# A change to a kernel

A Trainium2 kernel in raw Bass. Each change is traced through the code before it is run; then its result is given, and at the end why.

## The inputs

From the reference program:

~~~python
kernel_name = 'mk_xattn_seq_d1_seqx_r2_0a49e6'
~~~

The reference program's inputs, by name, type and shape:

~~~text
x: float32 [8, 1024, 512]
ctx_1024: float32 [8, 64, 512]
L0_xattn_wq: float32 [512, 512]
L0_xattn_wk: float32 [512, 512]
L0_xattn_wv: float32 [512, 512]
L0_xattn_bq: float32 [512]
L0_xattn_bk: float32 [512]
L0_xattn_bv: float32 [512]
L0_xattn_wo: float32 [512, 512]
L0_xattn_bo: float32 [512]
L0_xattn_ln1_g: float32 [512]
L0_xattn_ln1_b: float32 [512]
L0_xattn_ln2_g: float32 [512]
L0_xattn_ln2_b: float32 [512]
L0_xattn_w1: float32 [512, 2048]
L0_xattn_b1: float32 [2048]
L0_xattn_w2: float32 [2048, 512]
L0_xattn_b2: float32 [512]
~~~

## The kernel

This version passes the check below. Parts that the changes do not touch are left out, as marked.

~~~python
from contextlib import ExitStack
import numpy as np
import concourse.bass as bass
from concourse import mybir
F32 = mybir.dt.float32
F16 = mybir.dt.float16
BF16 = mybir.dt.bfloat16
I32 = mybir.dt.int32
ALU = mybir.AluOpType
ACT = mybir.ActivationFunctionType
AX_X = mybir.AxisListType.X
AX_XY = mybir.AxisListType.XY
P = 128
D = 512
KT = D // P
HEADS = 16
HD = D // HEADS
GH = P // HD
BATCH = 8
SQ = 1024
SC = 64
NCTX = BATCH * SC
FF = 2048
NJ = FF // P
CHUNK = 512
TT = CHUNK // P
HALF = CHUNK // 2
NCHUNK = BATCH * SQ // CHUNK
# ... lines 29 to 31 left out
TINY = 1e-18
# ... lines 33 to 37 left out
PLAN = {
# ... lines 39 to 44 left out
    23: [("V", 0), ("V", 1)], 24: [("V", 2), ("V", 3)],
    25: [("O", 0), ("O", 1), ("G", 0), ("O", 2), ("G", 1), ("D", 0), ("O", 3), ("G", 2), ("D", 1),
         ("G", 3), ("D", 2), ("D", 3)],
    27: [("N", 0), ("N", 1), ("N", 2), ("N", 3)],
# ... lines 49 to 71 stand in the diff
    eng.wait_ge(sem, value)
def cross_attention_block(nc, x, context, wq, wk, wv, bq, bk, bv, wo, bo,
# ... lines 74 to 77 left out
    with ExitStack() as ctx:
        def sb(name, shape, dt):
            return ctx.enter_context(nc.sbuf_tensor(name, shape, dt))
        def sem(name):
            return ctx.enter_context(nc.semaphore(name))
        wq_hi, wq_lo = (sb(n, [P, KT, D], F16) for n in ("wq_hi", "wq_lo"))
        wo_hi, wo_lo = (sb(n, [P, KT, D], F16) for n in ("wo_hi", "wo_lo"))
        PIECE = KT * D
        N1, N2 = FF // D, NJ // KT
# ... lines 87 to 91 left out
        w1_raw = [w2_all[:, :].bitcast(F32)[:, n * PIECE:(n + 1) * PIECE].rearrange("p (k n) -> p k n", k=KT)
                  for n in range(N1)]
        early = [w1_all[:, n * PIECE:(n + 1) * PIECE].rearrange("p (k n) -> p k n", k=KT) for n in range(6)]
        wk_hi, wk_lo, wv_hi, wv_lo, ctxT_hi, ctxT_lo = early
        early_f32 = w1_all[:, 6 * PIECE:].bitcast(F32)
        bv_row = early_f32[:, 0:D]
# ... lines 98 to 109 left out
        q_full = [carve(CHUNK) for _ in range(2)]
# ... lines 111 to 129 left out
        ctx_raw, wk_raw, wv_raw, wq_raw, wo_raw = (raw(raw_at, n) for n in range(5))
        unused = arena[:, gelu_at + PIECE:gelu_at + PIECE + PIECE // 2].bitcast(BF16)
# ... lines 132 to 136 left out
        aT_hi, aT_lo = act_T[:, 0], act_T[:, 1]
        qT_words = sb("qT", [P, 2 * KT * CHUNK], F16)
        qT = qT_words[:, :].rearrange("p (a k n) -> p a k n", a=2, k=KT)
        phl = qT_words[:, :].rearrange("p (t a n) -> p t a n", t=2, a=2)
        qT_hi, qT_lo = qT[:, 0], qT[:, 1]
# ... lines 142 to 148 stand in the diff
        v_sb = sb("v_sb", [P, 2, BATCH, D], F16)
        bo_row = sb("bo_row", [P, D], F32)
        b2_row = sb("b2_row", [P, D], F32)
# ... lines 152 to 154 left out
        W2_ORDER = (2, 3, 0, 1)
        NV = 6 * KT + NJ
        vec_rows = sb("vec_rows", [NV, P], F32)
        cols = sb("cols", [P, NV], F32)
        BQ, BK, G1, B1LN, G2, B2LN, B1F = (KT * n for n in range(7))
        bqp = sb("bqp", [P, KT], F32)
        bkp = sb("bkp", [P, KT], F32)
# ... lines 162 to 181 stand in the diff
        mv = sb("mv", [P, 2 * TT, 2], F32)
        ve = sb("ve", [P, 2 * TT], F32)
# ... lines 184 to 187 left out
        def col(n):
            return scales[:, n:n + 1]
        ff2_ps = ctx.enter_context(nc.psum_tensor("ff2_ps", [P, TT, D], F32))
# ... lines 191 to 200 stand in the diff
        vecs_loaded = sem("vecs_loaded")
        bv_loaded = sem("bv_loaded")
# ... lines 203 to 205 left out
        cols_ps = sem("cols_ps")
        cols_set = sem("cols_set")
# ... lines 208 to 218 stand in the diff
        conv_lo = sem("conv_lo")
        kv_ps = sem("kv_ps")
        wv_scaled = sem("wv_scaled")
        wv_out = sem("wv_out")
        kv_full_set, kv_hi, kv_out = (sem(n) for n in ("kv_full_set", "kv_hi", "kv_out"))
# ... lines 224 to 230 left out
        blk_set = sem("blk_set")
        masked = sem("masked")
        (t_ps, q_ps, s_ps, v_ps, o_ps, h_ps, ff1_done, ff2_done) = (sem(n) for n in (
            "t_ps", "q_ps", "s_ps", "v_ps", "o_ps", "h_ps", "ff1_done", "ff2_done"))
# ... lines 235 to 239 left out
        t_hi, t_lo, q_out, q_hi, q_lo, s_max, s_sub, e_set, s_sum, s_rec, p_norm = (sem(n) for n in (
            "t_hi", "t_lo", "q_out", "q_hi", "q_lo", "s_max", "s_sub", "e_set", "s_sum", "s_rec", "p_norm"))
# ... lines 242 to 249 left out
        CONV_K = convert_pieces(wk_raw, lambda k: col(AK), wk_hi, wk_lo)
        CONV_Q = convert_pieces(wq_raw, lambda k: gs1[:, k:k + 1], wq_hi, wq_lo)
# ... lines 252 to 259 left out
        CONV_FIRST = len(conversions)
        for piece, n in ((convert_w2, 0), (convert_w1, 1), (convert_w1, 2), (convert_w2, 1), (convert_w1, 3),
                         (convert_w2, 2), (convert_w2, 3)):
# ... lines 263 to 270 stand in the diff
                elif position < 7:
                    n = [2 * position - 5, 2 * position - 4]
                else:
                    n = [position + 2]
# ... lines 275 to 292 left out
        def _(sp):
            sp.dma_start(ctx_raw, ctx_rows).then_inc(ctx_loaded, 16)
            sp.dma_start(wk_raw, wk.rearrange("(k p) n -> p k n", p=P)).then_inc(w_loaded[W_K], 16)
            row = 0
            for v in (bq, bk, ln1_g, ln1_b, ln2_g, ln2_b, b1):
# ... lines 298 to 308 stand in the diff
                for q in range(GH):
                    for e in range(2):
                        at = (8 * s + 2 * q + e) * HD
                        sp.dma_start(wo_raw[q * HD:(q + 1) * HD, 2 * s + e], wo[at:at + HD, :]
                                     ).then_inc(w_loaded[W_O], 16)
# ... lines 314 to 321 left out
            def move_values(n, batches):
                even, odd = slice(batches.start, batches.stop, 2), slice(batches.start + 1, batches.stop, 2)
                sp.wait_ge(kv_out, KT + batches.stop // 2)
                for a in range(2):
                    for half in (slice(0, SC), slice(SC, P)):
                        sp.dma_start(v_sb[half, a, odd, :], v_sb[SC:P, a, even, :]).then_inc(v_moved, 16)
# ... lines 328 to 335 stand in the diff
                sp.dma_start_transpose(pT_blocks[t],
                                       prob_halves(c, t).rearrange("p a n -> p (a n)")).then_inc(z_moved[t], 16)
            def load_x(c, t):
                sp.wait_ge(x1_set, 4 * c + t + 1)
                sp.dma_start(x_sb[:, t], x_tiles[4 * c + (TT + t)]).then_inc(x_loaded[t], 16)
            def move_norm(c, n, into, moved):
                t = n % TT
                sp.wait_ge(n_lo, 8 * c + (n - 7))
                sp.sem_inc(moves_begun, 1)
                sp.dma_start_transpose(into[:, :, :, t * P:(t + 1) * P].rearrange("p a k n -> p (a k) n"),
                                       norm_hl[:, t].rearrange("p a n -> p (a n)")).then_inc(moved[t], 16)
            def slot(c, par, attn, ff, batch):
# ... lines 348 to 356 stand in the diff
                        sp.wait_ge(conv_lo, len(conversions))
                    for t in range(TT):
# ... lines 359 to 376 left out
        def _(pool):
# ... lines 378 to 383 left out
                                    base=0, pattern=[[0, HEADS // 2], [-1, SC]], channel_multiplier=1).then_inc(const_set, 1)
            def rstd_of(c, n):
# ... lines 386 to 400 stand in the diff
            def values_low(n):
# ... lines 402 to 410 stand in the diff
                    for a in range(2):
                        keys = kT_sb[:, a, :, bass.ds(batch * SC, SC)]
                        nc.gpsimd.tensor_tensor(
                            kblk[:, a], keys.unsqueeze(2).to_broadcast([P, KT, 2, SC]),
                            mask_k[:, :].unsqueeze(1).unsqueeze(3).to_broadcast([P, KT, 2, SC]),
                            ALU.mult).then_inc(blk_set, 1)
# ... lines 417 to 424 left out
                def normalise(t):
                    pool.wait_ge(s_rec, 4 * c + t + 1)
                    pr = probs[t].rearrange("p (h k) -> p h k", k=SC)
                    nc.gpsimd.tensor_tensor(pr, pr, rsum[:, t, :].unsqueeze(2).to_broadcast([P, HEADS, SC]),
                                            ALU.mult).then_inc(p_norm, 1)
                def add_b2():
                    pool.wait_ge(ln_out, 8 * c)
                    for t in range(TT):
                        nc.gpsimd.tensor_tensor(x1[1 - par][:, t], x1[1 - par][:, t], b2_row[:, :], ALU.add
                                                ).then_inc(x1b_set, 1)
                if not attn:
                    add_b2()
# ... lines 437 to 449 stand in the diff
                else:
                    if batch is not None:
                        pool.wait_ge(v_ps, 4 * c)
                        pool.wait_ge(q_ps, 4 * c + 1)
# ... lines 454 to 467 left out
        def _(act):
# ... lines 469 to 475 stand in the diff
                    if n == conv_w1[piece] - KT and piece >= N1 // 2:
                        act.wait_ge(conv_lo, conv_w2[piece - N1 // 2])
                nc.scalar.activation(hi, src, ACT.Copy, scale=scale).then_inc(conv_hi, 1)
# ... lines 479 to 508 stand in the diff
                    done, into, hi = (t_ps, t_hi, aT_hi) if kind == "T" else (h_ps, h_hi, hT[par][:, 0])
                    act.wait_ge(done, 4 * c + t + 1)
                    nc.scalar.activation(hi[:, :, t * P:(t + 1) * P], bank.rearrange("p (k n) -> p k n", k=KT),
                                         ACT.Copy).then_inc(into, 1)
                elif kind in "GA":
                    ahead, n = (0, TT + t) if kind == "G" else (1, t)
                    if ahead and isinstance(c, int) and c == NCHUNK - 1:
# ... lines 516 to 522 stand in the diff
                    act.wait_ge(q_ps, 4 * c + t + 1)
# ... lines 524 to 531 stand in the diff
                    nc.scalar.activation(probs[t], probs[t], ACT.Exp, scale=col(CE)).then_inc(e_set, 1)
                elif kind == "Z":
                    act.wait_ge(p_norm, 4 * c + t + 1)
                    if t < 2:
                        act.wait_ge(s_ps, 4 * c + TT)
                        wait(act, z_moved[t], 16 * c)
# ... lines 538 to 547 left out
            def values_full(n):
                act.wait_ge(kv_ps, KT + n + 1)
                act.wait_ge(kv_out, KT + n - 1)
                nc.scalar.activation(kv_full[n % 2], ff1_ps[:, n % 2, :], ACT.Copy, scale=col(CV)
                                     ).then_inc(kv_full_set, 1)
# ... lines 553 to 571 stand in the diff
                    if first and 2 * g == BIAS_COLUMNS_AT:
                        bias_rows(1, D, bias_rows_sb)
                    if ff and g < NJ:
# ... lines 575 to 577 left out
                        else:
                            wait(act, g_lo, NJ * c + (-NJ))
                        nc.scalar.activation(gelu_full[g % 2], ff1_ps[:, g % 2, :], ACT.Gelu,
                                             bias=b1p[:, g:g + 1], scale=col(C1)).then_inc(g_full, 1)
                    for position in (2 * g, 2 * g + 1):
# ... lines 583 to 598 stand in the diff
            links = [0]
            def link(ins):
                links[0] += 1
                ins.then_inc(chain, 1)
                dve.wait_ge(chain, links[0])
# ... lines 604 to 608 left out
            for h in range(GH):
                last = nc.vector.memset(mask_k[HD * h:HD * (h + 1), h % 2:h % 2 + 1], 1.0)
# ... lines 611 to 644 left out
            def maximum_rows(n):
                w = widths[n]
                dve.wait_ge(rows_ps[n], 1)
                link(nc.vector.reduce_max(row_max[0:w, n:n + 1], turned[n], AX_X))
                nc.vector.tensor_scalar(on_diagonal[0:w, n, 0:w], ident[0:w, 0:w], row_max[0:w, n:n + 1], None,
                                        ALU.mult).then_inc(diagonal_set[n], 1)
# ... lines 651 to 653 left out
            def absmax(n, src, axis=AX_X, done=None):
                nc.vector.tensor_reduce(maxima[:, n:n + 1], src, axis, ALU.max, apply_absolute_value=True
                                        ).then_inc(done or chain, 1)
                links[0] += done is None
            dve.wait_ge(ctx_loaded, 16)
            absmax(MC, ctx_raw, AX_XY)
            dve.wait_ge(w_loaded[W_K], 16)
            absmax(MK, wk_raw, AX_XY)
            dve.wait_ge(cols_ps, 1)
            nc.vector.tensor_copy(cols[:, :], at_ps[:, 0, 0:NV]).then_inc(cols_set, 1)
# ... lines 664 to 674 stand in the diff
                return power[:, first:(first if last is None else last) + 1]
            def r(first, last=None):
                return inverse[:, first:(first if last is None else last) + 1]
            def gm(first, last=None):
                return gmax[:, first:(first if last is None else last) + 1]
            def sc(first, last=None):
                return scales[:, first:(first if last is None else last) + 1]
            def times(out, *terms):
                src, *rest = terms
                if len(rest) == 1:
                    link(nc.vector.tensor_scalar(out, src, rest[0], None, ALU.mult))
                else:
                    link(nc.vector.tensor_scalar(out, src, rest[0], rest[1], ALU.mult, ALU.mult))
            def powers(first, last):
                link(nc.vector.tensor_scalar(a(first, last).bitcast(I32), bounds(first, last).bitcast(I32),
                                             0x7F800000, None, ALU.bitwise_and))
# ... lines 691 to 706 stand in the diff
                dve.wait_ge(ctx_hi, k + 1)
# ... lines 708 to 715 stand in the diff
            def first_stats(t):
# ... lines 717 to 725 stand in the diff
                times(sc(AQ), r(LQ), 2.0 ** 13)
                times(gs1[:, :], cols[:, G1:G1 + KT], col(AQ))
                times(sc(SQY), r(LBQ), 2.0 ** 14)
# ... lines 729 to 769 stand in the diff
                low(aT_lo[:, :, rows], at_ps[:, t % 2, :].rearrange("p (k n) -> p k n", k=KT), 1.0,
                    aT_hi[:, :, rows], t_lo)
                if t < 2:
                    norm_apply(c, t + 2, x_sb[:, t + 2])
            T_step(0, 0)
            T_step(0, 1)
            for n in range(CONV_K, CONV_Q):
# ... lines 777 to 791 stand in the diff
                        w2_scales()
                for n in conversions_at(c, position):
                    convert(n)
            def slot(c, par, attn, ff, batch):
                last = isinstance(c, int) and c == NCHUNK - 1
                def step(kind, t):
                    bank = at_ps[:, t % 2, :]
# ... lines 799 to 888 left out
        def _(pe):
            def triple(out_ap, pairs):
                last, n = None, 3 * len(pairs)
                i = 0
                for (s_hi, s_lo), (m_hi, m_lo) in pairs:
                    for s, m in ((s_hi, m_hi), (s_hi, m_lo), (s_lo, m_hi)):
                        last = nc.tensor.matmul(out_ap, s, m, start=(i == 0), stop=(i == n - 1))
                        i += 1
                return last
            pe.wait_ge(const_set, 1)
            pe.wait_ge(ctx_loaded, 16)
            for k in range(KT):
                for n in range(KT):
                    last = nc.tensor.transpose(ff2_ps[:, k, n * P:(n + 1) * P], ctx_raw[:, n, k * P:(k + 1) * P],
                                               ident[:, :])
            last.then_inc(ctxT_ps, 1)
            pe.wait_ge(vecs_loaded, 7 * 16)
            nc.tensor.transpose(at_ps[:, 0, 0:NV], vec_rows[:, :], ident[0:NV, 0:NV]).then_inc(cols_ps, 1)
# ... lines 907 to 914 stand in the diff
                nc.tensor.matmul(spread[n], ones[0:widths[n], :], on_diagonal[0:widths[n], n, 0:widths[n]],
                                 start=True, stop=True).then_inc(gmax_ps[n], 1)
            def bias_rows(n, ln_b, weight):
                quarter = P // KT
                for k in range(KT):
                    for m in range(KT):
                        w = weight(k, m)
                        last = nc.tensor.matmul(bias_bank[n][m * quarter:(m + 1) * quarter, 0:w.shape[-1]],
                                                cols[:, ln_b + k:ln_b + k + 1].to_broadcast([P, quarter]), w,
                                                start=(k == 0), stop=(k == KT - 1))
                last.then_inc(bias_rows_ps[n], 1)
            def bias_columns(n, width, rows):
                pe.wait_ge(bias_rows_set[n], 1)
                for b in range(width // P):
                    last = nc.tensor.transpose(bias_cols[n][:, b * P:(b + 1) * P], rows[:, b * P:(b + 1) * P],
                                               ident[:, :])
                last.then_inc(biases_ps[n], 1)
            pe.wait_ge(cols_set, 1)
            maximum_rows(0)
# ... lines 934 to 940 stand in the diff
                                               ident[:, :])
                last.then_inc(done, 1)
            def T_step(c, t):
                pe.wait_ge(ln_out, 8 * c + t + 1)
                if t < 2:
                    wait(pe, h_lo, 4 * c + (t - 1))
# ... lines 947 to 979 stand in the diff
                def step(kind, t):
                    bank = at_ps[:, t % 2, :]
                    rows = slice(t * P, (t + 1) * P)
                    if kind == "T":
# ... lines 984 to 993 stand in the diff
                            pe.wait_ge(q_out, 4 * c + (t - 1))
                        triple(bank, [((wq_hi[:, k, rows], wq_lo[:, k, rows]), (aT_hi[:, k], aT_lo[:, k]))
                                      for k in range(KT)]).then_inc(q_ps, 1)
                    elif kind == "S":
# ... lines 998 to 1005 left out
                        for g in range(KT):
                            for i, (s, a) in enumerate(((0, 0), (0, 1), (1, 0))):
                                for e in range(2):
                                    half = slice(SC * e, SC * (e + 1))
                                    last = nc.tensor.matmul(halves(c, t)[:, e, g * P:(g + 1) * P], qT[half, s, g, rows],
# ... lines 1011 to 1041 left out
                    elif kind == "H":
# ... lines 1043 to 1047 left out
                        transposes(xhat[:, t % 2, :], bank, h_ps)
                old = hT[1 - par]
                for g in range(GROUPS):
# ... lines 1051 to 1060 stand in the diff
                            pe.wait_ge(conv_lo, conv_w1[g // KT])
                        if g == 0 and isinstance(c, int) and c == 1:
# ... lines 1063 to 1070 left out
                        cut = slice(g % KT * P, (g % KT + 1) * P)
# ... lines 1072 to 1119 left out
~~~

## The check

Each version is built for the chip and then run in the instruction-level simulator with its race detector on. The run must end, and the outputs must be finite and agree with the reference within bounds. A version can fail by a data race, a semaphore race, a deadlock, NaN or inf, wrong values, a read of memory that it has not written, or a refusal by the build. The simulator fills memory that was never written with NaN and refuses most reads of bytes that still belong to an earlier tile. The race detector takes semaphore waits and drains, with what follows from them, as order. Queue order serves between TensorE's matmuls and transposes, except in the row-tile case below; on another engine it does not order a compute instruction's write after an earlier compute instruction's read, whatever the distance. It also counts as data races, when nothing orders them, two engines on one PSUM bank and 32-partition quadrant, reads included; two matmuls from different row tiles of one tiling mode into one bank and quadrant; and two Pool instructions in which different Q7 cores both read or both write the same 16 partitions, the cores being counted from each operand's start partition. A wait on an engine's compute instruction covers its earlier compute instructions. Most reads of SBUF or PSUM bytes last written under another tensor's name are refused, padding included.

## Change 1, to the kernel above

~~~diff
--- before.py
+++ after.py
@@ -49,23 +49,26 @@
     29: [("A", 0), ("A", 1), ("C", 0), ("A", 2)], 30: [("C", 1), ("A", 3), ("C", 2)], 31: [("C", 3)],
 }
 PLAN_FIRST = {
-    0: [("Q", 0)], 1: [("Q", 1)], 2: [("Q", 2)], 3: [("Q", 3)],
-    4: [("S", 0)], 5: [("W", 2)], 6: [("S", 1), ("E", 0), ("U", 0)], 7: [("W", 3)],
-    8: [("S", 2), ("E", 1), ("U", 1)], 9: [("S", 3), ("E", 2), ("U", 2)], 10: [("E", 3), ("U", 3)],
-    12: [("Z", 0), ("L", 0)], 13: [("Z", 1), ("L", 1)], 14: [("Z", 2), ("L", 2)], 15: [("Z", 3), ("L", 3)],
-    16: [("V", 0), ("V", 1)], 17: [("V", 2), ("V", 3)],
+    0: [("Q", 0), ("Q", 1)], 2: [("Q", 2)], 3: [("Q", 3)],
+    4: [("S", 0), ("S", 1)], 5: [("E", 0)], 6: [("U", 0), ("S", 2), ("E", 1)],
+    7: [("W", 0), ("X", 0), ("Y", 0), ("U", 1)], 8: [("S", 3), ("E", 2), ("Z", 0), ("L", 0)],
+    9: [("W", 1), ("U", 2), ("E", 3)], 10: [("X", 1), ("U", 3), ("Z", 1), ("L", 1)],
+    11: [("W", 2), ("X", 2)], 12: [("Z", 2), ("L", 2)], 13: [("W", 3), ("Z", 3), ("L", 3)],
+    14: [("Y", 1)], 15: [("Y", 2)], 16: [("X", 3), ("Y", 3)],
+    17: [("V", 0), ("V", 1)], 18: [("V", 2), ("V", 3)],
     19: [("O", 0)], 20: [("O", 1)], 21: [("O", 2)], 22: [("O", 3)],
     23: [("H", 0)], 24: [("H", 1)], 25: [("H", 2)], 26: [("H", 3)],
     27: [("N", 0), ("N", 1)], 28: [("N", 2), ("N", 3)],
     29: [("A", 0), ("A", 1), ("C", 0), ("A", 2)], 30: [("C", 1), ("A", 3), ("C", 2)], 31: [("C", 3)],
 }
-W1_SUMS_AT = (0, 1, 2)
-W2_SUMS_AT = (3, 4, 20, 21)
+W1_SUMS_AT = (0, 2, 4, 6)
+W2_SUMS_AT = (19, 20, 21, 22)
 BIAS_ROWS_AT, BIAS_COLUMNS_AT = 10, 12
-SCALES_AT = 14
-REDUCE_AT = {2: (12, 14), 3: (24, 26)}
-CONV_FROM = 15
-W2_SCALES_AT = 26
+FF_BIAS_AT, SCALES_AT = 13, 16
+REDUCE_AT = {2: (0, 0), 3: (14, 16), 4: (22, 24)}
+CONV_AT = {13: (0, 1, 2, 3), 17: (4, 5), 18: (6, 7)}
+VALUES_AT = 3
+W2_SCALES_AT = 25
 def wait(eng, sem, value):
     if isinstance(value, int) and value <= 0:
         return
@@ -142,7 +145,7 @@
         phl_spare = norm_hl[:, :, :, :].rearrange("p (u v) a n -> p u (v a n)", u=2).rearrange(
             "p u (a n) -> p u a n", a=2)
         def spare(c, t):
-            return t >= 2
+            return t >= 2 and isinstance(c, int) and c == 0
         def prob_halves(c, t):
             return phl_spare[:, t - 2] if spare(c, t) else phl[:, t % 2]
         kT_sb = sb("kT_sb", [P, 2, KT, NCTX], F16)
@@ -162,20 +165,20 @@
         b1p = sb("b1p", [P, NJ], F32)
         gs1 = sb("gs1", [P, KT], F32)
         gs2 = sb("gs2", [P, KT], F32)
-        MC, MK, MV, MBK, MBV, MQ, MG1, MBQ, MO, MG2, MB1, M1 = range(12)
+        MC, MK, MBK, MG1, MG2, MQ, MBQ, MV, MO, MBV, MB1, M1 = range(12)
         M2 = M1 + N1
-        ROUNDS = (slice(MC, MQ), slice(MQ, MO), slice(MO, M2), slice(M2, M2 + N2))
+        ROUNDS = (slice(MC, MQ), slice(MQ, MV), slice(MV, MB1), slice(MB1, M2), slice(M2, M2 + N2))
         maxima = sb("maxima", [P, M2 + N2], F32)
         gmax = sb("gmax", [P, M2 + N2], F32)
-        row_max = sb("row_max", [P, 4], F32)
-        on_diagonal = sb("on_diagonal", [P, 4, 8], F32)
+        row_max = sb("row_max", [P, 5], F32)
+        on_diagonal = sb("on_diagonal", [P, 5, 8], F32)
         ones = sb("ones", [P, P], F32)
-        LC, LK, LV, LBK, LBV, LQ, LBQ, L1, LO, LBG, L2 = range(11)
+        LC, LK, LBK, LQ, LBQ, LV, LO, LBV, L1, LBG, L2 = range(11)
         bound = sb("bound", [P, 11], F32)
         power = sb("power", [P, 11], F32)
         inverse = sb("inverse", [P, 11], F32)
         tmp = sb("tmp", [P, 2], F32)
-        AC, AK, AV, SK, SV, CK, CV, AQ, SQY, CQ, CE, A1, AO, SG, C1, CO, A2, C2 = range(18)
+        AC, AK, SK, CK, AQ, SQY, CQ, CE, AV, AO, SV, CV, CO, A1, SG, C1, A2, C2 = range(18)
         scales = sb("scales", [P, 18], F32)
         minus_half = sb("minus_half", [P, 1], F32)
         stats = sb("stats", [P, 2 * TT, 6], F32)
@@ -191,10 +194,11 @@
         ff1_ps = ctx.enter_context(nc.psum_tensor("ff1_ps", [P, 2, CHUNK], F32))
         at_ps = ctx.enter_context(nc.psum_tensor("at_ps", [P, 2, CHUNK], F32))
         widths = [r.stop - r.start for r in ROUNDS]
-        turned = [(at_ps[:, 0, :] if n < 2 else ff2_ps[:, 3, :])[0:w, P:2 * P] for n, w in enumerate(widths)]
-        spread = [(at_ps[:, 0, :] if n < 2 else ff2_ps[:, 3, :])[:, 2 * P:2 * P + w] for n, w in enumerate(widths)]
-        bias_bank = (at_ps[:, 1, :], ff1_ps[:, 0, :])
-        bias_cols = (at_ps[:, 0, :], ff1_ps[:, 1, :])
+        round_bank = (at_ps[:, 0, :], ff2_ps[:, 3, :], ff2_ps[:, 3, :], ff2_ps[:, 2, :], ff2_ps[:, 3, :])
+        turned = [bank[0:w, P:2 * P] for bank, w in zip(round_bank, widths)]
+        spread = [bank[:, 2 * P:2 * P + w] for bank, w in zip(round_bank, widths)]
+        bias_bank = (at_ps[:, 1, :], ff2_ps[:, 2, :])
+        bias_cols = (at_ps[:, 0, :], ff2_ps[:, 3, :])
         w_loaded = [sem(f"w_loaded{n}") for n in range(4 + N1 + N2)]
         W_K, W_V, W_Q, W_O, W_1, W_2 = 0, 1, 2, 3, 4, 4 + N1
         ctx_loaded = sem("ctx_loaded")
@@ -208,11 +212,12 @@
         ctxT_ps = sem("ctxT_ps")
         bias_rows_ps, bias_rows_set, biases_ps = ([sem(f"{n}{i}") for i in range(2)] for n in (
             "bias_rows_ps", "bias_rows_set", "biases_ps"))
-        max_ready, scales_ready, rows_ps, diagonal_set, gmax_ps = ([sem(f"{n}{i}") for i in range(4)] for n in (
+        max_ready, scales_ready, rows_ps, diagonal_set, gmax_ps = ([sem(f"{n}{i}") for i in range(5)] for n in (
             "max_ready", "scales_ready", "rows_ps", "diagonal_set", "gmax_ps"))
         sums_ready = sem("sums_ready")
         kv_scales_ready = sem("kv_scales_ready")
         chain = sem("chain")
+        table_set = sem("table_set")
         pool_chain = sem("pool_chain")
         ctx_hi, ctx_lo = sem("ctx_hi"), sem("ctx_lo")
         conv_hi = sem("conv_hi")
@@ -263,8 +268,7 @@
             piece(n)
         def conversions_at(c, position):
             if isinstance(c, int) and c == 0:
-                n = position - CONV_FROM
-                return [CONV_Q + n] if 0 <= n < CONV_FIRST - CONV_Q else []
+                return [CONV_Q + n for n in CONV_AT.get(position, ())]
             if isinstance(c, int) and c == 1:
                 if position < 4:
                     n = [position - 1] if position else []
@@ -298,11 +302,11 @@
                 n = v.shape[0] // P
                 sp.dma_start(vec_rows[row:row + n, :], v.rearrange("(k p) -> k p", p=P)).then_inc(vecs_loaded, 16)
                 row += n
-            sp.dma_start(wv_raw, wv.rearrange("(k p) n -> p k n", p=P)).then_inc(w_loaded[W_V], 16)
-            sp.dma_start(bv_row, bv.rearrange("(a n) -> a n", a=1).to_broadcast([P, D])).then_inc(bv_loaded, 16)
             sp.dma_start(wq_raw, wq.rearrange("(k p) n -> p k n", p=P)).then_inc(w_loaded[W_Q], 16)
             for t in range(TT):
                 sp.dma_start(x_sb[:, t], x_tiles[t]).then_inc(x_loaded[t], 16)
+            sp.dma_start(wv_raw, wv.rearrange("(k p) n -> p k n", p=P)).then_inc(w_loaded[W_V], 16)
+            sp.dma_start(bv_row, bv.rearrange("(a n) -> a n", a=1).to_broadcast([P, D])).then_inc(bv_loaded, 16)
             for v, dst in ((bo, bo_row[:, :]), (b2, b2_row[:, :])):
                 sp.dma_start(dst, v.rearrange("(a n) -> a n", a=1).to_broadcast([P, D])).then_inc(rows_loaded, 16)
             for s in range(2):
@@ -328,8 +332,6 @@
                 sp.wait_ge(v_moved, (6 * n + 4) * 16)
                 for a in range(2):
                     sp.dma_start(v_sb[SC:P, a, even, :], v_sb[0:SC, a, even, :]).then_inc(v_moved, 16)
-            move_values(0, slice(0, 2))
-            move_values(1, slice(2, BATCH))
             def move_probs(c, t):
                 sp.wait_ge(z_lo, 4 * c + t + 1)
                 sp.sem_inc(moves_begun, 1)
@@ -348,9 +350,12 @@
                 first = isinstance(c, int) and c == 0
                 loads = attn and not (isinstance(c, int) and c == NCHUNK - 1)
                 if attn:
+                    if first:
+                        move_values(0, slice(0, 2))
                     for t in range(TT):
                         move_probs(c, t)
-                    if isinstance(c, int) and c == 0:
+                    if first:
+                        move_values(1, slice(2, BATCH))
                         for n in W2_ORDER[2:]:
                             load_w2(n)
                     if isinstance(c, int) and c == 1:
@@ -386,15 +391,15 @@
                 pool.wait_ge(ln_ve, 8 * c + n + 1)
                 nc.gpsimd.tensor_tensor(rstd[:, n:n + 1], ve[:, n:n + 1], minus_half[:, :], ALU.pow
                                         ).then_inc(ln_rstd, 1)
-            for k in range(KT):
-                pool.wait_ge(wv_scaled, k + 1)
-                nc.gpsimd.tensor_tensor(wv_lo[:, k], wv_raw[:, k], wv_hi[:, k], ALU.subtract).then_inc(wv_out, 1)
+            for n in range(2):
+                rstd_of(0, n)
             pool.wait_ge(const_dve, 1)
             for m in range(KT):
                 pool.wait_ge(kv_hi, m + 1)
                 nc.gpsimd.tensor_tensor(kT_sb[:, 1, m], kv_full[m % 2], kT_sb[:, 0, m], ALU.subtract
                                         ).then_inc(kv_out, 1)
-                rstd_of(0, m)
+                if m < 2:
+                    rstd_of(0, 2 + m)
             def values_bias(n):
                 pool.wait_ge(kv_full_set, KT + n + 1)
                 nc.gpsimd.tensor_tensor(kv_full[n % 2], kv_full[n % 2], bv_row, ALU.add).then_inc(v_biased, 1)
@@ -402,9 +407,6 @@
                 pool.wait_ge(kv_hi, KT + n + 1)
                 nc.gpsimd.tensor_tensor(v_sb[:, 1, 2 * n], kv_full[n % 2], v_sb[:, 0, 2 * n], ALU.subtract
                                         ).then_inc(kv_out, 1)
-            for n in range(2):
-                values_bias(n)
-                values_low(n)
             def slot(c, par, attn, ff, batch):
                 first = isinstance(c, int) and c == 0
                 def key_blocks():
@@ -437,13 +439,19 @@
                     return
                 if first:
                     key_blocks()
+                    for k in range(KT):
+                        pool.wait_ge(wv_scaled, k + 1)
+                        nc.gpsimd.tensor_tensor(wv_lo[:, k], wv_raw[:, k], wv_hi[:, k], ALU.subtract
+                                                ).then_inc(wv_out, 1)
+                    values_bias(0)
+                    values_low(0)
+                    for t in range(TT):
+                        normalise(t)
+                    for n in range(1, KT):
+                        values_bias(n)
+                        values_low(n)
                     pool.wait_ge(v_moved, 6 * 16)
                     batch_values()
-                    for n in range(2, KT):
-                        values_bias(n)
-                        values_low(n)
-                    for t in range(TT):
-                        normalise(t)
                     pool.wait_ge(v_moved, 12 * 16)
                     pool.wait_ge(rows_loaded, 2 * 16)
                     add_bo()
@@ -469,7 +477,7 @@
             def convert(n):
                 src, scale, hi, lo = conversions[n]
                 if n == CONV_FIRST:
-                    act.wait_ge(scales_ready[3], 1)
+                    act.wait_ge(scales_ready[4], 1)
                 for piece in range(N2):
                     if n == conv_w2[piece] - KT:
                         act.wait_ge(conv_lo, conv_w1[piece])
@@ -479,30 +487,37 @@
             def magnitudes(n, sums_before):
                 act.wait_ge(w_loaded[n], HEADS * 16 if n == W_O else 16)
                 wait(act, sums_ready, sums_before)
-                src, column = ((wo_raw, MO) if n == W_O else (w1_raw[n - W_1], M1 + n - W_1) if n < W_2 else
+                src, column = ((wq_raw, MQ) if n == W_Q else (wv_raw, MV) if n == W_V else (wo_raw, MO) if n == W_O else (w1_raw[n - W_1], M1 + n - W_1) if n < W_2 else
                                (w2_raw[n - W_2], M2 + n - W_2))
                 nc.scalar.activation(unused, src.rearrange("p k n -> p (k n)"), ACT.Abs,
                                      accum_out=maxima[:, column:column + 1]).then_inc(sums_ready, 1)
             def bias_rows(n, width, into):
                 act.wait_ge(bias_rows_ps[n], 1)
                 nc.scalar.activation(into, bias_bank[n][:, 0:width], ACT.Copy).then_inc(bias_rows_set[n], 1)
+            act.wait_ge(chain, 3)
+            nc.scalar.activation(unused[:, 0:1], minus_half[:, :], ACT.Copy).then_inc(table_set, 1)
+            act.wait_ge(table_set, 1)
+            magnitudes(W_Q, 0)
             act.wait_ge(ctxT_ps, 1)
             act.wait_ge(scales_ready[0], 1)
             for k in range(KT):
                 nc.scalar.activation(ctxT_hi[:, k], ctxT_banks[k], ACT.Copy, scale=col(AC)).then_inc(ctx_hi, 1)
                 convert(k)
-            bias_rows(0, P, q_full[0][:, 0:P])
-            for k in range(KT):
-                nc.scalar.activation(wv_hi[:, k], wv_raw[:, k], ACT.Copy, scale=col(AV))
-                nc.scalar.activation(wv_raw[:, k], wv_raw[:, k], ACT.Copy, scale=col(AV)).then_inc(wv_scaled, 1)
+                if k == 1:
+                    bias_rows(0, P, q_full[0][:, 0:P])
             act.wait_ge(kv_scales_ready, 1)
-            for m in range(KT):
+            def keys_out(m):
                 act.wait_ge(kv_ps, m + 1)
                 if m >= 2:
                     act.wait_ge(kv_out, m - 1)
                 for into, done in ((kv_full[m % 2], kv_full_set), (kT_sb[:, 0, m], kv_hi)):
                     nc.scalar.activation(into, ff1_ps[:, m % 2, :], ACT.Identity,
                                          bias=bkp[:, m:m + 1], scale=col(CK)).then_inc(done, 1)
+            def values_scaled():
+                act.wait_ge(scales_ready[2], 1)
+                for k in range(KT):
+                    nc.scalar.activation(wv_hi[:, k], wv_raw[:, k], ACT.Copy, scale=col(AV))
+                    nc.scalar.activation(wv_raw[:, k], wv_raw[:, k], ACT.Copy, scale=col(AV)).then_inc(wv_scaled, 1)
             def step(c, par, kind, t):
                 bank = at_ps[:, t % 2, :]
                 if kind in "TH":
@@ -516,7 +531,7 @@
                         return
                     act.wait_ge(ln_out, 8 * c + (8 * ahead + n + 1))
                     wait(act, q_moved[t] if kind == "G" else h_moved[t], 16 * c)
-                    if kind == "G" or isinstance(c, int) and c == 0:
+                    if isinstance(c, int) and c == 0:
                         act.wait_ge(z_moved[2 + t // 2], 16 * c + 16)
                     nc.scalar.activation(norm_hl[:, t, 0], xhat[:, t % 2], ACT.Copy).then_inc(n_hi, 1)
                 elif kind == "Q":
@@ -524,8 +539,9 @@
                     wait(act, q_lo, 4 * c + (t - 1))
                     nc.scalar.activation(q_full[t % 2], bank, ACT.Identity, bias=bqp[:, t:t + 1],
                                          scale=col(CQ)).then_inc(q_out, 1)
-                elif kind == "W":
+                elif kind == "X":
                     values_full(t)
+                elif kind == "Y":
                     values_high(t)
                 elif kind == "E":
                     act.wait_ge(s_sub, 4 * c + t + 1)
@@ -553,19 +569,19 @@
             def values_high(n):
                 act.wait_ge(v_biased, n + 1)
                 nc.scalar.activation(v_sb[:, 0, 2 * n], kv_full[n % 2], ACT.Copy).then_inc(kv_hi, 1)
+            keys_out(0)
+            keys_out(1)
             step(0, 0, "T", 0)
             step(0, 0, "T", 1)
-            values_full(0)
+            keys_out(2)
             act.wait_ge(scales_ready[1], 1)
             for n in range(CONV_K, CONV_Q):
                 convert(n)
-            values_high(0)
             step(0, 0, "T", 2)
-            values_full(1)
             step(0, 0, "T", 3)
-            values_high(1)
-            magnitudes(W_O, 0)
-            magnitudes(W_1, 1)
+            keys_out(3)
+            magnitudes(W_V, 1)
+            magnitudes(W_O, 2)
             def slot(c, par, attn, ff, batch):
                 first = isinstance(c, int) and c == 0
                 for g in range(GROUPS):
@@ -583,16 +599,18 @@
                         if attn:
                             for kind, t in plan(c, position):
                                 step(c, par, kind, t)
-                        if first and position == CONV_FROM:
-                            act.wait_ge(scales_ready[2], 1)
+                        if first and position == SCALES_AT + 1:
+                            act.wait_ge(scales_ready[3], 1)
                         for n in conversions_at(c, position):
                             convert(n)
                         if first and position in W1_SUMS_AT:
-                            n = W1_SUMS_AT.index(position) + 1
-                            magnitudes(W_1 + n, n + 1)
+                            n = W1_SUMS_AT.index(position)
+                            magnitudes(W_1 + n, n + 3)
                         if first and position in W2_SUMS_AT:
                             n = W2_SUMS_AT.index(position)
-                            magnitudes(W_2 + W2_ORDER[n], N1 + n + 1)
+                            magnitudes(W_2 + W2_ORDER[n], N1 + n + 3)
+                        if first and position == VALUES_AT:
+                            values_scaled()
             slots(act, slot, loads=True)
         @block.vector
         def _(dve):
@@ -664,11 +682,7 @@
             dve.wait_ge(cols_set, 1)
             absmax(MG1, cols[:, G1:G1 + KT])
             absmax(MBK, cols[:, BK:BK + KT])
-            absmax(MG2, cols[:, G2:G2 + KT])
-            dve.wait_ge(w_loaded[W_V], 16)
-            absmax(MV, wv_raw, AX_XY)
-            dve.wait_ge(bv_loaded, 16)
-            absmax(MBV, bv_row, done=max_ready[0])
+            absmax(MG2, cols[:, G2:G2 + KT], done=max_ready[0])
             def bounds(first, last=None):
                 return bound[:, first:(first if last is None else last) + 1]
             def a(first, last=None):
@@ -691,16 +705,15 @@
                 link(nc.vector.reciprocal(r(first, last), a(first, last)))
             maximum_rows(0)
             maxima_everywhere(0)
-            link(nc.vector.tensor_scalar(bounds(LC, LV), gm(MC, MV), TINY, None, ALU.max))
-            times(tmp[:, :], bounds(LK, LV), bounds(LC), float(D))
-            link(nc.vector.tensor_tensor(bounds(LBK, LBV), tmp[:, :], gm(MBK, MBV), ALU.add))
-            powers(LC, LBV)
-            nc.vector.tensor_scalar(sc(AC, AV), r(LC, LV), 2.0 ** 13, None, ALU.mult).then_inc(scales_ready[0], 1)
+            link(nc.vector.tensor_scalar(bounds(LC, LK), gm(MC, MK), TINY, None, ALU.max))
+            times(tmp[:, 0:1], bounds(LK), bounds(LC), float(D))
+            link(nc.vector.tensor_tensor(bounds(LBK), tmp[:, 0:1], gm(MBK), ALU.add))
+            powers(LC, LBK)
+            nc.vector.tensor_scalar(sc(AC, AK), r(LC, LK), 2.0 ** 13, None, ALU.mult).then_inc(scales_ready[0], 1)
             dve.wait_ge(scales_ready[0], 1)
-            times(sc(SK, SV), r(LBK, LBV), 2.0 ** 14)
-            times(tmp[:, :], r(LBK, LBV), a(LC), 2.0 ** -12)
-            link(nc.vector.tensor_tensor(sc(CK, CV), tmp[:, :], a(LK, LV), ALU.mult))
-            times(bv_row, bv_row, col(SV))
+            times(sc(SK), r(LBK), 2.0 ** 14)
+            times(tmp[:, 0:1], r(LBK), a(LC), 2.0 ** -12)
+            link(nc.vector.tensor_tensor(sc(CK), tmp[:, 0:1], a(LK), ALU.mult))
             nc.vector.tensor_scalar(bkp[:, :], cols[:, BK:BK + KT], col(SK), None, ALU.mult
                                     ).then_inc(kv_scales_ready, 1)
             for k in range(KT):
@@ -708,8 +721,6 @@
                 low(ctxT_lo[:, k], ctxT_banks[k], col(AC), ctxT_hi[:, k], ctx_lo)
                 convert(k)
             def query_bias():
-                dve.wait_ge(w_loaded[W_Q], 16)
-                absmax(MQ, wq_raw, AX_XY)
                 dve.wait_ge(biases_ps[0], 1)
                 link(nc.vector.tensor_tensor(bqp[:, :], bias_cols[0][:, 0:P:P // KT], cols[:, BQ:BQ + KT], ALU.add))
                 absmax(MBQ, bqp[:, :], done=max_ready[1])
@@ -717,9 +728,8 @@
                 dve.wait_ge(x_loaded[t], 16)
                 norm_stats(0, t, x_sb[:, t])
             def query_scales():
-                maximum_rows(1)
                 maxima_everywhere(1)
-                link(nc.vector.tensor_scalar(gm(MQ, MG1), gm(MQ, MG1), TINY, None, ALU.max))
+                link(nc.vector.tensor_scalar(gm(MG1, MQ), gm(MG1, MQ), TINY, None, ALU.max))
                 times(bounds(LQ), gm(MQ), gm(MG1))
                 link(nc.vector.scalar_tensor_tensor(bounds(LBQ), bounds(LQ), LN_BOUND, gm(MBQ), ALU.mult, ALU.add))
                 powers(LQ, LBQ)
@@ -729,41 +739,53 @@
                 times(sc(CQ), r(LBQ), a(LQ), 2.0 ** -9)
                 times(sc(CE), a(LBQ), a(LBK), 2.0 ** -28 * float(HD) ** -0.5)
                 nc.vector.tensor_scalar(bqp[:, :], bqp[:, :], col(SQY), None, ALU.mult).then_inc(scales_ready[1], 1)
+            def value_scales():
+                link(nc.vector.tensor_scalar(bounds(LV, LO), gm(MV, MO), TINY, None, ALU.max))
+                times(tmp[:, 0:1], bounds(LV), bounds(LC), float(P))
+                link(nc.vector.tensor_tensor(bounds(LBV), tmp[:, 0:1], gm(MBV), ALU.add))
+                powers(LV, LBV)
+                times(sc(AV, AO), r(LV, LO), 2.0 ** 13)
+                times(sc(SV), r(LBV), 2.0 ** 14)
+                times(tmp[:, 0:1], r(LBV), a(LC), 2.0 ** -12)
+                link(nc.vector.tensor_tensor(sc(CV), tmp[:, 0:1], a(LV), ALU.mult))
+                times(sc(CO), a(LBV), a(LO), 2.0 ** -27)
+                nc.vector.tensor_scalar(bv_row, bv_row, col(SV), None, ALU.mult).then_inc(scales_ready[2], 1)
+                dve.wait_ge(scales_ready[2], 1)
+            for t in range(2):
+                first_stats(t)
             query_bias()
-            for t in range(TT):
+            maximum_rows(1)
+            for t in range(2, TT):
                 first_stats(t)
-            query_scales()
             for t in range(2):
                 norm_apply(0, t, x_sb[:, t])
+            query_scales()
             def feed_forward_bias():
                 dve.wait_ge(biases_ps[1], 1)
                 link(nc.vector.tensor_tensor(
                     b1p[:, :].rearrange("p (n b) -> p b n", b=KT),
                     bias_cols[1].rearrange("p (b n r) -> p b n r", b=KT, n=N1)[:, :, :, 0],
                     cols[:, B1F:B1F + NJ].rearrange("p (n b) -> p b n", b=KT), ALU.add))
-                absmax(MB1, b1p[:, :], done=max_ready[2])
+                absmax(MB1, b1p[:, :], done=max_ready[3])
             def feed_forward_scales():
                 link(nc.vector.reduce_max(tmp[:, 0:1], gm(M1, M2 - 1), AX_X))
                 link(nc.vector.tensor_scalar(tmp[:, 0:1], tmp[:, 0:1], TINY, None, ALU.max))
                 link(nc.vector.tensor_scalar(tmp[:, 1:2], gm(MG2), TINY, None, ALU.max))
-                link(nc.vector.tensor_scalar(bounds(LO), gm(MO), TINY, None, ALU.max))
                 times(bounds(L1), tmp[:, 0:1], tmp[:, 1:2])
                 link(nc.vector.scalar_tensor_tensor(bounds(LBG), bounds(L1), LN_BOUND, gm(MB1), ALU.mult, ALU.add))
                 powers(L1, LBG)
-                times(sc(A1, AO), r(L1, LO), 2.0 ** 13)
+                times(sc(A1), r(L1), 2.0 ** 13)
                 times(gs2[:, :], cols[:, G2:G2 + KT], col(A1))
                 times(sc(SG), r(LBG), 2.0 ** 14)
-                times(sc(C1), a(L1), 2.0 ** -23)
-                nc.vector.tensor_scalar(sc(CO), a(LBV), a(LO), 2.0 ** -27, ALU.mult, ALU.mult
-                                        ).then_inc(scales_ready[2], 1)
-                dve.wait_ge(scales_ready[2], 1)
+                nc.vector.tensor_scalar(sc(C1), a(L1), 2.0 ** -23, None, ALU.mult).then_inc(scales_ready[3], 1)
+                dve.wait_ge(scales_ready[3], 1)
             def w2_scales():
                 link(nc.vector.reduce_max(bounds(L2), gm(M2, M2 + N2 - 1), AX_X))
                 link(nc.vector.tensor_scalar(bounds(L2), bounds(L2), TINY, None, ALU.max))
                 powers(L2, L2)
                 times(sc(C2), a(LBG), a(L2), 2.0 ** -27)
-                nc.vector.tensor_scalar(sc(A2), r(L2), 2.0 ** 13, None, ALU.mult).then_inc(scales_ready[3], 1)
-                dve.wait_ge(scales_ready[3], 1)
+                nc.vector.tensor_scalar(sc(A2), r(L2), 2.0 ** 13, None, ALU.mult).then_inc(scales_ready[4], 1)
+                dve.wait_ge(scales_ready[4], 1)
             def T_step(c, t):
                 dve.wait_ge(t_hi, 4 * c + t + 1)
                 rows = slice(t * P, (t + 1) * P)
@@ -777,15 +799,19 @@
                 convert(n)
             T_step(0, 2)
             T_step(0, 3)
+            dve.wait_ge(bv_loaded, 16)
+            absmax(MBV, bv_row, done=max_ready[2])
             def aside(c, position):
                 if isinstance(c, int) and c == 0:
-                    if position == BIAS_COLUMNS_AT:
+                    if position == FF_BIAS_AT:
                         feed_forward_bias()
                     for n, (rows_at, spread_at) in REDUCE_AT.items():
                         if position == rows_at:
                             maximum_rows(n)
                         if position == spread_at:
                             maxima_everywhere(n)
+                    if position == 0:
+                        value_scales()
                     if position == SCALES_AT:
                         feed_forward_scales()
                     if position == W2_SCALES_AT:
@@ -907,8 +933,7 @@
             def maximum_rows(n):
                 if n < len(ROUNDS) - 1:
                     pe.wait_ge(max_ready[n], 1)
-                if n >= 2:
-                    pe.wait_ge(sums_ready, N1 + 1 if n == 2 else N1 + N2 + 1)
+                wait(pe, sums_ready, (0, 1, 3, N1 + 3, N1 + N2 + 3)[n])
                 nc.tensor.transpose(turned[n], maxima[:, ROUNDS[n]], ident[:, :]).then_inc(rows_ps[n], 1)
             def maxima_everywhere(n):
                 pe.wait_ge(diagonal_set[n], 1)
@@ -934,7 +959,6 @@
             maxima_everywhere(0)
             pe.wait_ge(w_loaded[W_Q], 16)
             bias_rows(0, B1LN, lambda k, m: wq_raw[:, k, m * P:(m + 1) * P])
-            bias_columns(0, P, q_full[0])
             def transposes(source, bank, done):
                 for k in range(KT):
                     last = nc.tensor.transpose(bank[:, k * P:(k + 1) * P], source[:, k * P:(k + 1) * P],
@@ -947,33 +971,43 @@
                 else:
                     pe.wait_ge(t_lo, 4 * c + (t - 1))
                 transposes(xhat[:, t % 2, :], at_ps[:, t % 2, :], t_ps)
-            pe.wait_ge(ctx_lo, KT)
-            pe.wait_ge(conv_lo, CONV_K)
-            for m in range(KT):
-                if m >= 2:
-                    pe.wait_ge(kv_hi, m - 1)
+            def term(out_ap, k, stationary, moving):
+                for i, (s, m) in enumerate(((0, 0), (0, 1), (1, 0))):
+                    last = nc.tensor.matmul(out_ap, stationary[s], moving[m], start=(k == 0 and i == 0),
+                                            stop=(k == KT - 1 and i == 2))
+                return last
+            def keys(k, m):
                 cut = slice(m * P, (m + 1) * P)
-                triple(ff1_ps[:, m % 2, :], [((wk_hi[:, k, cut], wk_lo[:, k, cut]), (ctxT_hi[:, k], ctxT_lo[:, k]))
-                                             for k in range(KT)]).then_inc(kv_ps, 1)
-                if m == 0:
-                    maximum_rows(1)
-                elif m == 1:
+                return term(ff1_ps[:, m % 2, :], k, (wk_hi[:, k, cut], wk_lo[:, k, cut]), (ctxT_hi[:, k], ctxT_lo[:, k]))
+            for k in range(KT):
+                pe.wait_ge(ctx_lo, k + 1)
+                pe.wait_ge(conv_lo, k + 1)
+                for m in range(2):
+                    last = keys(k, m)
+                    if k == KT - 1:
+                        last.then_inc(kv_ps, 1)
+                if k == 1:
+                    bias_columns(0, P, q_full[0])
+            maximum_rows(1)
+            for m in range(2, KT):
+                pe.wait_ge(kv_hi, m - 1)
+                for k in range(KT):
+                    last = keys(k, m)
+                last.then_inc(kv_ps, 1)
+                if m == 2:
                     maxima_everywhere(1)
-            for t in range(2):
-                T_step(0, t)
-            pe.wait_ge(wv_out, KT)
+                for t in (2 * m - 4, 2 * m - 3):
+                    T_step(0, t)
             def values(n):
                 if n < 2:
                     pe.wait_ge(kv_hi, KT - 1 + n)
                 else:
                     pe.wait_ge(kv_full_set, KT + n - 1)
+                if n == 0:
+                    pe.wait_ge(wv_out, KT)
                 cut = slice(n * P, (n + 1) * P)
                 triple(ff1_ps[:, n % 2, :], [((ctxT_hi[:, k, cut], ctxT_lo[:, k, cut]), (wv_hi[:, k], wv_lo[:, k]))
                                              for k in range(KT)]).then_inc(kv_ps, 1)
-            for t in range(2, TT):
-                values(t - 2)
-                T_step(0, t)
-            pe.wait_ge(conv_lo, CONV_Q)
             pe.wait_ge(const_set, 2)
             pe.wait_ge(const_dve, 1)
             def slot(c, par, attn, ff, batch):
@@ -984,10 +1018,19 @@
                         T_step(c, t)
                     elif kind == "W":
                         values(t)
+                    elif kind == "Q" and c == 0 and t < 2:
+                        if t == 0:
+                            pe.wait_ge(t_lo, 4)
+                            for k in range(KT):
+                                pe.wait_ge(conv_lo, CONV_K + k + 1)
+                                for m in range(2):
+                                    cut = slice(m * P, (m + 1) * P)
+                                    last = term(at_ps[:, m, :], k, (wq_hi[:, k, cut], wq_lo[:, k, cut]),
+                                                (aT_hi[:, k], aT_lo[:, k]))
+                                    if k == KT - 1:
+                                        last.then_inc(q_ps, 1)
                     elif kind == "Q":
-                        if t == 0 and isinstance(c, int) and c == 0:
-                            pe.wait_ge(t_lo, 4)
-                        elif t == 0:
+                        if t == 0:
                             for n in range(TT):
                                 pe.wait_ge(q_moved[n], 16 * c)
                         elif t >= 2:
@@ -1051,10 +1094,8 @@
                     if isinstance(c, int) and c == 0 and 2 * g == BIAS_ROWS_AT:
                         for n in range(N1):
                             pe.wait_ge(w_loaded[W_1 + n], 16)
-                        pe.wait_ge(kv_full_set, KT + 3)
                         bias_rows(1, B2LN, lambda k, m: w1_raw[m][:, k])
                     if isinstance(c, int) and c == 0 and 2 * g == BIAS_COLUMNS_AT:
-                        pe.wait_ge(kv_full_set, KT + 4)
                         bias_columns(1, D, bias_rows_sb)
                     if ff and g < NJ:
                         if g % KT == 0 and isinstance(c, int) and c == 1:
~~~

### Trace

1. The diff in order.
   - PLAN_FIRST and the `*_AT` tables: new positions; step W is split into PE W, ACT X and ACT Y.
   - `spare` is true only for chunk 0.
   - Maxima, bound and scale columns are renumbered, ROUNDS goes from 4 to 5, and `row_max` and `on_diagonal` widen to 5.
   - Rounds 1, 2 and 4 use ff2_ps bank 3, and round 3 uses bank 2. Feed-forward bias uses ff2_ps banks 2 and 3.
   - Semaphore lists grow to 5 and `table_set` is new. `conversions_at` goes by table.
   - SP: wv and bv load after x, and `move_values` enters slot 0.
   - Pool: rstd earlier; wv_lo and value work in slot 0.
   - ACT: wq and wv sums, table warm-up, `keys_out`, `values_scaled`.
   - DVE: scales split, `value_scales` new. PE: keys k-outer for m<2, first Q pair k-outer, removed waits.

2. Column layout. MC..MG2 are 0..4, MQ 5, MBQ 6, MV 7, MO 8, MBV 9, MB1 10, M1 11..14, M2 15..18. Round widths are 5, 2, 3, 5, 4, within 8. `gm(MG1, MQ)` covers 3, 4, 5, all filled after round 1. `bounds(LC, LK)` is 0..1, `powers(LC, LBK)` 0..2, `powers(LQ, LBQ)` 3..4, `powers(LV, LBV)` 5..7. `sc(AV, AO)` is 8..9 against `r(LV, LO)` 5..6. Every range has matching widths.

3. Is `float(P)` in `value_scales` too small where `float(D)` stood? MV now comes from `accum_out` of Abs, a sum over 4 k and 512 n per partition. A column's sum over 512 rows is at most 128 times the largest such row sum, so P is a true bound. The looser LV shrinks scaled values by a few hundred times at most; hi plus lo in fp16 still resolves them. The scales cancel: CV is a(LC)·a(LV)/LBV·2^-12 (13+13-14), and CO keeps 2^-27.

4. sums_ready counts. W_Q waits 0 and makes 1; W_V waits 1; W_O waits 2; w1 waits 3..6 at positions 0, 2, 4, 6 and ends at 7; w2 waits 7..10 at 19..22 and ends at 11. PE waits (0, 1, 3, 7, 11). They agree, and one engine increments.

5. Warm-up: `act.wait_ge(chain, 3)` precedes the read of `minus_half`. Only DVE increments chain. Its memset is in left-out lines; the constant block precedes the absmax calls. Pool's early `rstd_of(0, 0)` waits ln_ve, a later DVE instruction. The two writes of `unused` are separated by `table_set`.

6. Prologue deadlock? ACT at k=1 waits bias_rows_ps[0], which PE gives before needing any ctx_lo. PE's k=1 `bias_columns` then waits bias_rows_set[0]. DVE runs stats 0 and 1, query bias, `maximum_rows(1)`, stats 2 and 3, two norm_apply, then query_scales. PE: keys 0 and 1, `maximum_rows(1)`, keys 2 (kv_hi 1), `maxima_everywhere(1)`, T0, T1, keys 3 (kv_hi 2), T2, T3. ACT: keys_out 0 and 1, T0, T1, keys_out 2 (kv_out 1), conversions, T2, T3, keys_out 3. Each wait names something already issued upstream, so no cycle.

7. PSUM. Round 1 enters ff2 bank 3 after PE's ctx_lo 4, so both ctxT readers are done. T0 enters at_ps bank 0 after ln_out 1, which follows DVE's read of bias_cols[0]. T1 enters bank 1, whose bias rows ACT finished before bias_rows_set[0]. Round 3 at 14 enters bank 2 after ACT's copy, through bias_rows_set[1]; round 4 enters bank 3 after DVE's bias read, through max_ready[3].

8. Values in slot 0. DVE at position 0 gives scales_ready[2], needing sums_ready 3, already issued. ACT at 3 rewrites wv_raw in place; its earlier Abs read is covered through sums_ready, PE and DVE. Pool forms wv_lo, and PE W0 at 7 waits wv_out 4.
   - n=0: kv_hi 3 for ff1 bank 0; X0 waits kv_ps 5 and kv_out 3; Y0 waits v_biased 1.
   - n=2: PE at 11 waits kv_full_set 5; X2 waits kv_out 5, from values_low(0), before the normalise calls.
   - n=3: PE at 13 waits 6 (X1 at 10); X3 at 16 waits kv_out 6, needing Y1 at 14. Pool places normalise 0..3 first, needing DVE's U3 at 10.
   No cycle. SP's `move_values(0)` needs kv_out 5, then probabilities, then `move_values(1)` needs kv_out 8; PE's V is at 17.

9. Conversions. Position 13 takes the next four with AO, known since ACT's position 3. Position 17 waits scales_ready[3], produced by DVE at 16 after round 3's spread. W2 scales at 25 follow the round 4 spread at 24.

10. The removed kv_full_set waits guarded ff1_ps banks, which the bias no longer uses. Could PE's bias rows at 10 meet a DVE read of scores in ff2 bank 2? `halves` is left out, so this stays open, without evidence that chunk 0 scores use bank 2. Bias columns at 12 follow ACT's scales_ready[2] wait, hence DVE's round 2 read of bank 3.

11. `spare` for later chunks: probability halves 2 and 3 now reuse `phl[:, t % 2]`. Both the writers and `move_probs` use `prob_halves`, and the G wait on z_moved goes consistently with norm_hl no longer being lent. The ACT wait for t ≥ 2 is in left-out lines. The next chunk's qT write follows V on PE, which needs all transposed probabilities.

12. `kind == "Q" and c == 0 and t < 2` lacks the `isinstance` guard used elsewhere. For integer c it is right: two groups in two separate at_ps banks, q_ps raised twice in order, with conv_lo 5..8 awaited per k. For a register-valued c the result depends on the builder's equality, which no printed line settles.

13. Counts, banks and orders close. The riskiest access is the reuse of `phl` halves by t ≥ 2 in later chunks, with the unguarded comparison next; the move of the wv rewrite is closed by `act.wait_ge(scales_ready[2], 1)`. The forecast is a pass, with residual risk of a race in unseen lines.

Verdict before the run: it passes the check (chance of passing: 69 in 100).

### Result

The version failed with a data race.

~~~text
RaceCondition: Single-core race (core 0)
READ(kT_sb) without proper synchronization with prior op WRITE(kT_sb) which is Pool instruction #16, but this READ is only synchronized with Pool instructions through #15.
Prior Instruction I-586 :  PL TensorTensor wait:S[kv_hi]>=3 out=[dt.float16@kT_sb_set+3072:[[4096, 128], [1, 512]]] in=[dt.float32@w1_all_set+6656:[[8192, 128], [1, 512]], dt.float16@kT_sb_set+1024:[[4096, 128], [1, 512]]] op=AluOpType.subtract  update:S[kv_out]++1
Current Instruction I-590 :  PL TensorTensor out=[dt.float16@arena_set+2560:[[34816, 128], [1, 512]]] in=[dt.float16@kT_sb_set+2048:[[4096, 128], [512, 4], [0, 2], [1, 64]], dt.float16@mask_k_set:[[2, 128], [0, 4], [1, 2], [0, 64]]] op=AluOpType.mult  update:S[blk_set]++1
~~~

## Trying a fix

The message names two Pool instructions. I-586 waits for `kv_hi` 3, so it is m = 2 of the key loop and writes `kT_sb[:, 1, 2]` (2048 + 2·512 = 3072). I-590 is a = 1 of `key_blocks`, which starts at 2048 and reads all four m. Nothing that Pool waits for covers I-586, #16, or the m = 3 write: `keys_out(3)` waits only for `kv_out` 2. Before the change, `values_bias` and `values_low` stood between; values_full(1) waits for `kv_out` 4, and its increment let Pool through `kv_full_set`. Moving them behind `key_blocks()` set off the race. The repair has to supply Pool's own completion of all four writes. A wait for `kv_out` KT in the first slot does so; the printed value steps already have such waits.

~~~diff
--- before.py
+++ after.py
@@ -439,4 +439,5 @@
                     return
                 if first:
+                    pool.wait_ge(kv_out, KT)
                     key_blocks()
                     for k in range(KT):
~~~

The four key subtractions are the first increments of `kv_out`, so the wait for 4 covers m = 2 and m = 3, and later increments come after it in Pool's order. All four were issued before the wait, so it cannot deadlock. The high halves are covered by `kv_hi` 4. The residual risk is a second fault behind this one: score banks against the moved bias rows, or the unseen waits around `phl`. Chance of passing: 66 in 100.

The patched version failed with a semaphore race.

~~~text
SemaphoreRace: SP (I-113) increments semaphore 168:v_moved from 96 to 112 and is not ordered after Pool (I-625)'s wait for it >= 96, which can be met by SP (I-98) (incremented it to 80), SP (I-99) (incremented it to 96) and also by SP (I-99) (incremented it to 96) and this update: on hardware the wait may pass after either.
~~~

### A second try, on top of the first

The run shows the first fault gone; another that it hid now shows. `move_values(0, ...)` raises `v_moved` six times, to 96, and Pool waits for 96 before `batch_values()`. SP's I-113, an increment of `move_values(1, ...)`, can run ahead of that wait. SP reaches it after `kv_out` KT + 4 = 8. Formerly `values_low(2)` and `values_low(3)` stood behind Pool's wait, so 8 implied that the wait had passed. The change put them in front of it, and SP itself never waits for I-98 and I-99 before the second move. A repair can order I-113 after the increments that Pool counts. A wait of SP for 96 before `move_values(1, ...)` does that and keeps Pool's new order. No other printed wait on `v_moved` has this gap.

~~~diff
--- before.py
+++ after.py
@@ -356,4 +356,5 @@
                         move_probs(c, t)
                     if first:
+                        sp.wait_ge(v_moved, 6 * 16)
                         move_values(1, slice(2, BATCH))
                         for n in W2_ORDER[2:]:
~~~

All six DMAs of `move_values(0, ...)` are issued before the new wait and depend on nothing behind it, so it cannot deadlock. Every increment past 96 then follows the first 96, which makes Pool's wait unambiguous; the later waits for 160 and 192 keep their counts. The remaining risk is a third hidden fault, chiefly in the reuse of `phl` or in score banks whose lines are left out. Chance of passing: 70 in 100.

The patched version passed the check.

The run confirms both waits together; the patched version was not run on a chip. `sp.wait_ge(v_moved, 6 * 16)` cures the second fault by real order, and Pool keeps the order that the change gave it. It gives up the overlap of the last two DMAs of the first move with the second move. Moving Pool's wait and `batch_values()` ahead of `for n in range(1, KT):` may serve instead; the body of `batch_values()` is in left-out lines.

## Why change 1 failed

Two rules decide the case. By the check and the message, Pool queue order does not order a Pool read after a Pool write; a semaphore wait that covers the write, directly or through other waits, or a drain has to stand between. For a wait for at least a count, an increment beyond that count is safe when it is ordered after the wait, or after the increments that the wait counted; in the first patched version it was ordered after neither.

Chip harm from the first fault is unclear. Both operands start at partition 0, so each core reads what it wrote itself. The Trainium skill's GPSIMD reference states the stale read for partitions that a different core wrote.

The trace in hindsight. Step 8 went wrong twice. It followed PE, ACT and SP waits for the values but passed over the first Pool call, `key_blocks()`. It also gave SP's counts, 5 and 8, without asking whether Pool's `v_moved` wait still came before the second move. Step 1 had noted the moved Pool work, yet no step listed the order that left with the prologue loop of `values_bias(n)` and `values_low(n)`, or with the loop after `batch_values()`. Step 13's "Counts, banks and orders close" did not hold.

Step 3 also understates the looser bound: a sum over 4·512 = 2048 entries can exceed the largest by up to 2048 times, not "a few hundred times at most". The doubts about `phl` and `c == 0` concern lines that the patched version leaves alone, and it passed.

To carry over. When a block is moved away from between a Pool producer and a Pool consumer, or across a Pool wait, recompute which semaphore value the remaining waits prove for each producer iteration, including proofs that ran through another engine's wait. Then check for each wait on a count that later increments still come after it, or after the increments that it counts.
